# A change to a kernel

A Trainium2 kernel in raw Bass. Each change is traced through the code before it is run; then its result is given, and at the end why.

## The inputs

From the reference program:

~~~python
kernel_name = 'mk_xattn_seq_d4_seqx_r4_3a11d9'
~~~

The reference program's inputs, by name, type and shape:

~~~text
x: float32 [8, 112, 512]
ctx_1024: float32 [8, 375, 256]
pos_1xS: int32 [1, 112]
mask_BxS_ik0: int32 [8, 112]
mask_BxS2_bk0: bool [8, 375]
L0_xattn_ln_in_w: float32 [512]
L0_xattn_ln_post_attn_w: float32 [512]
L0_xattn_ln_post_cross_w: float32 [512]
L0_xattn_v_qkv: float32 [512, 1536]
L0_xattn_l_qkv: float32 [512, 1536]
L0_xattn_v_dense: float32 [512, 512]
L0_xattn_l_dense: float32 [512, 512]
L0_xattn_cq_w: float32 [512, 256]
L0_xattn_ckv_w: float32 [256, 512]
L0_xattn_cdense_w: float32 [256, 512]
L0_xattn_v_gate: float32 [512, 1376]
L0_xattn_v_up: float32 [512, 1376]
L0_xattn_v_down: float32 [1376, 512]
L0_xattn_l_gate: float32 [512, 1376]
L0_xattn_l_up: float32 [512, 1376]
L0_xattn_l_down: float32 [1376, 512]
L1_xattn_ln_q_g: float32 [512]
L1_xattn_ln_q_b: float32 [512]
L1_xattn_Wq: float32 [512, 1024]
L1_xattn_Wkv: float32 [256, 2048]
L1_xattn_Wo: float32 [1024, 512]
L1_xattn_attn_gate: float32 [1]
L1_xattn_ln_ff_g: float32 [512]
L1_xattn_ln_ff_b: float32 [512]
L1_xattn_W1: float32 [512, 2048]
L1_xattn_W2: float32 [2048, 512]
L1_xattn_ff_gate: float32 [1]
L2_xattn_W_mem: float32 [512, 256]
L2_xattn_W_gate: float32 [512, 1024]
L2_xattn_b_gate: float32 [512]
L2_xattn_norm_w: float32 [512]
L3_xattn_ln_q_g: float32 [512]
L3_xattn_ln_q_b: float32 [512]
L3_xattn_Wq: float32 [512, 1024]
L3_xattn_Wkv: float32 [256, 2048]
L3_xattn_Wo: float32 [1024, 512]
L3_xattn_attn_gate: float32 [1]
L3_xattn_ln_ff_g: float32 [512]
L3_xattn_ln_ff_b: float32 [512]
L3_xattn_W1: float32 [512, 2048]
L3_xattn_W2: float32 [2048, 512]
L3_xattn_ff_gate: float32 [1]
~~~

## The kernel

This version passes the check below. Parts that the changes do not touch are left out, as marked.

~~~python
from contextlib import ExitStack
import concourse.bass as bass
from concourse import mybir
F32 = mybir.dt.float32
F32R = mybir.dt.float32r
U8 = mybir.dt.uint8
I32 = mybir.dt.int32
ALU = mybir.AluOpType
ACT = mybir.ActivationFunctionType
AX_X = mybir.AxisListType.X
P = 128
SCRATCH = 1024
B, S, D = 8, 112, 512
T = B * S
HALF = T // 2
BPH = B // 2
KD = D // P
S2, CC, KEYS = 375, 256, 125
KC = CC // P
CH = S2 // KEYS
NH = 16
ITILES = 11
INNER = 1024
FF = 2048
BLOCKS = 8
SLOT = BLOCKS * P
RAW_RING = 3
# ... lines 28 to 34 stand in the diff
          ("kv1", 4), ("Wq1", 4), ("Wo1", 4), ("kv3", 4), ("ff1", 16), ("mem", 1), ("memT", 1), ("gate", 4),
          ("Wq3", 4), ("Wo3", 4), ("ff3", 16)]
STORED0 = {}
N_STORED = 0
# ... lines 39 to 42 left out
ETILES = 2 * ITILES
# ... lines 44 to 82 left out
VECS = ["L0_xattn_ln_in_w", "L0_xattn_ln_post_cross_w", "L0_xattn_ln_post_attn_w",
# ... lines 84 to 86 left out
C_ID, C_MEAN, C_ROT, C_COS, C_SIN, C_CAUSAL, C_POS, C_EVEN, C_ODD, C_H4, C_H8, C_END = (
    0, 128, 256, 384, 512, 640, 752, 753, 754, 755, 759, 767)
NORMS = [("rms", "L0_xattn_ln_in_w", None, 1e-6), ("rms", "L0_xattn_ln_post_cross_w", None, 1e-6),
         ("rms", "L0_xattn_ln_post_attn_w", None, 1e-6),
# ... lines 91 to 96 stand in the diff
        self.count = {"act": 0, "dve": 0}
        self.tiles = {}
        self.order = []
    def add(self, key, who):
        self.count[who] += 1
        self.tiles[key] = (self.n, who, self.count[who])
# ... lines 103 to 105 left out
class Attention:
    def __init__(self, name, nh, nk, group, outgroup, mask, k_heads, v_heads, sem):
        self.name, self.nh, self.nk, self.group, self.outgroup, self.mask = name, nh, nk, group, outgroup, mask
        self.chunks = 1 if nk <= P else CH
        self.kw = nk // self.chunks
        self.steps = B * nh
# ... lines 112 to 117 stand in the diff
        self.exped = sem(name + "_exped")
        self.recip = sem(name + "_recip")
        self.scaled = sem(name + "_scaled")
        self.turned = sem(name + "_turned")
        self.probs_out = sem(name + "_probs_out")
        self.summed = sem(name + "_summed")
        self.out = sem(name + "_out")
        self.k_high = sem(name + "_k_high")
        self.mask_in = [sem(f"{name}_mask_in{i}") for i in range(2)]
        self.masked = sem(name + "_masked")
def build(nc, xT, ctxF, ctxK, kmask, tt, ttT, pos, walls, vecs, gates, consts, outT):
    ctx = ExitStack()
    with ctx:
        place = [SCRATCH + 128]
        def at(name, shape, dt, offset):
            return nc.alloc_sbuf_tensor_at(name, shape, dt, offset=offset)
        def sb(name, shape, dt=F32):
            size = 1 if dt == U8 else 4
            for d in shape[1:]:
                size *= d
            offset = place[0]
            place[0] += -(-size // 32) * 32
            return at(name, shape, dt, offset)
# ... lines 141 to 153 left out
        nh_ = sb("nh", [P, KD, T], F32R)
# ... lines 155 to 178 left out
        mask8 = sb("mask8", [S, 2, S2], U8)
        maskf = sb("maskf", [S, 2, S2])
# ... lines 181 to 183 left out
        o_s = place[0]
# ... lines 185 to 188 left out
        o_n = place[0]
        sq = sb("sq", [P, 2, HALF])
        total = sb("total", [P, HALF])
        std = sb("std", [P, HALF])
        rstd = sb("rstd", [P, HALF])
# ... lines 194 to 199 left out
        sinT = sb("sinT", [P, S])
        gate_in = sb("gate_in", [P, 4])
        gate_t = sb("gate_t", [P, 4])
        o_p = place[0]
        pick = sb("pick", [P, S])
        onehot = at("onehot", [S, S], F32, o_p)
        nmin = sb("nmin", [S, NPROB])
        rsum = sb("rsum", [S, NPROB])
# ... lines 208 to 221 stand in the diff
        def pool_bank(n):
            return psum[:, n % POOL, :]
        def s_bank(s):
            return psum[0:S, 3 + s % 2, :]
        def t_bank(g):
            return psum[:, 5 + g % 2, :]
# ... lines 228 to 231 left out
        causal = cst[0:S, C_CAUSAL:C_CAUSAL + S]
# ... lines 233 to 262 left out
        chain = sem("chain")
# ... lines 264 to 267 left out
        sq_used = sem("sq_used")
        summed_up = sem("summed_up")
        std_used = sem("std_used")
        normed = sem("normed")
        centred = sem("centred")
        att_self = Attention("self", NH, S, 4, 4, "causal", 0, 0, sem)
        att_c0 = Attention("cross0", NH, S2, 1, 8, None, 8, 16, sem)
        att_1 = Attention("cross1", NH, S2, 1, 4, "keys", 2, 4, sem)
        att_2 = Attention("memory", 1, S2, 1, 1, None, 0, 0, sem)
        att_3 = Attention("cross3", NH, S2, 1, 4, "keys", 2, 4, sem)
# ... lines 278 to 282 left out
        turn_of = {key: i for i, key in enumerate(order)}
        ln_turn = {key: i for i, key in enumerate([o for o in order if NORMS[o[0]][0] == "ln"])}
        split_turn = {key: i for i, key in enumerate([o for o in order if o[0] != 5])}
        def norm_done(eng, nn, half, k=KD - 1):
            eng.wait_ge(normed, turn_of[nn, half] * KD + k + 1)
        def tile_done(eng, key):
            _, who, count = plan.tiles[key]
            eng.wait_ge(emptied[who], count)
# ... lines 291 to 294 left out
        def by_half(ms, mpc, hooks):
            seq = []
            for half in range(2):
                for m in range(ms):
                    seq.append(("tile", half, m, m // mpc))
                    seq += hooks.get((half, m), [])
            return seq
        def qk_order(hooks):
            seq = []
            for group in range(2):
                for half in range(2):
                    for m in range(4 * group, 4 * group + 4):
# ... lines 307 to 312 stand in the diff
                out.setdefault(key, []).append(("norm", nn, half, p))
            return out
        def both(*hooks):
            out = {}
            for h in hooks:
                for key, v in h.items():
                    out[key] = out.get(key, []) + v
            return out
        SEQ = {
            "qk": [("norm", 0, 0, "s"), ("norm", 0, 0, "v"), ("table",), ("norm", 0, 0, "f")] + qk_order(parts(0, 1, s=(0, 0, 0), v=(0, 0, 1), f=(0, 0, 1))),
# ... lines 323 to 346 stand in the diff
        HIDDEN = {"mlp": ETILES, "ff1": 16, "ff3": 16}
        hid0 = {"mlp": 0, "ff1": 2 * ETILES, "ff3": 2 * ETILES + 32}
        def hid_no(name, half, m):
# ... lines 350 to 352 left out
        X_OF_NORM = {1: "dense", 2: "cdense", 3: "mlp", 4: "Wo1", 7: "Wo3"}
        def x_ready(eng, nn, half, k):
# ... lines 355 to 360 left out
            elif nn == 3:
                eng.wait_ge(acc_used, mlp_out("mlp", half) + k + 1)
            elif nn == 1:
                eng.wait_ge(dense_done, half * KD + k + 1)
            else:
                tile_done(eng, (X_OF_NORM[nn], half, k))
        def norm_src(nn):
            return fused if nn == 5 else x
        RAW = [("qk",) + it[1:3] for it in SEQ["qk"] if it[0] == "tile"]
# ... lines 370 to 379 stand in the diff
            for part, shift in enumerate((first, second)):
                if (s - shift) % a.v_heads == 0:
                    out.append(("V", (s - shift) // a.v_heads, part))
            return [u for u in out if u[1] < a.steps // (a.k_heads if u[0] == "K" else a.v_heads)]
        def keys_of(a, i):
            return kk[:, i % a.k_slots] if i % a.k_slots < 2 else kk2
        def head_of(a, s):
            h = s % a.nh
# ... lines 388 to 390 left out
        def _(pe):
# ... lines 392 to 435 left out
                    n = begin_tile(("var", nn, half), "act")
# ... lines 437 to 446 left out
            def stage(name, rhs_of, nblocks, who, mpc, ready=None, nn=None):
                seq = SEQ[name]
                seen = set()
                key = (lambda it: (it[1], it[3])) if name == "gate" else (lambda it: (0, it[3]))
                last_use = {key(it): j for j, it in enumerate(seq) if it[0] == "tile"}
                for j, it in enumerate(seq):
# ... lines 453 to 461 left out
                    first, seen = half not in seen, seen | {half}
# ... lines 463 to 484 left out
            def mlp(name, nn):
# ... lines 486 to 510 left out
                items = SEQ[name]
                for j, it in enumerate(items):
# ... lines 513 to 517 left out
                    src = [(nh_[:, k, hcols(half)], nl_[:, k, hcols(half)]) for k in range(KD)]
# ... lines 519 to 533 left out
            def project(a, kind, i, part):
                heads = a.k_heads if kind == "K" else a.v_heads
                b, g = i * heads // NH, i * heads % NH // heads
                width = CC if a is att_c0 else INNER
                L = a.name[-1]
                both_w = (kv0h, kv0l) if a is att_c0 else (kvwh, kvwl)
                w = [t[:, 0:KC * 2 * width].rearrange("p (k n) -> p k n", k=KC) for t in both_w]
                c = [ctxh[:, b % 2], ctxl[:, b % 2]]
                pe.wait_ge(split_l, SPLIT_NO[0, "ctx" + L, b] + 1)
                if i == 0:
                    pe.wait_ge(split_l, SPLIT_NO[USES_OF["kv" + L][-1]] + 1)
                n = begin_tile((a.name, kind, i, part), "dve" if kind == "K" else "act")
                if kind == "K":
                    cols = slice(g * P, (g + 1) * P)
                    last = product3(pool_bank(n)[:, 0:376], [(w[0][:, k, cols], w[1][:, k, cols], c[0][:, k, :], c[1][:, k, :])
                                                             for k in range(KC)])
                else:
                    cols = slice(width + g * 2 * P, width + (g + 1) * 2 * P)
                    for j in ((0, 1), (2,))[part]:
                        keys = slice(j * KEYS, (j + 1) * KEYS)
                        last = product3(pool_bank(n)[0:KEYS, j % 2 * 2 * P:(j % 2 + 1) * 2 * P],
                                        [(c[0][:, k, keys], c[1][:, k, keys], w[0][:, k, cols], w[1][:, k, cols])
                                         for k in range(KC)])
                last.then_inc(tile_ready, 1)
            def scores(a, s):
# ... lines 559 to 567 left out
                if a.mask == "keys" and s % 8 == 0:
                    pe.wait_ge(split_l, SPLIT_NO[0, "q" + a.name[-1], s // 8] + 1)
                if a.k_heads and s % a.k_heads == 0:
                    tile_done(pe, (a.name, "K", s // a.k_heads, 0))
                if a is att_2:
                    if s >= 2:
                        pe.wait_ge(a.exped, s - 1)
                    product(s_bank(s)[:, 0:a.nk], [(hw[:, k, bcols(b)], ctxb[:, b % 2, k, 0:S2]) for k in range(KC)])\
# ... lines 576 to 582 stand in the diff
                    for t in (s, s + 1):
                        h = head_of(a, t)
                        if a is att_self:
                            rows = slice(32 * (h % 4), 32 * (h % 4) + 32)
                            q, k = qT[rows, h // 4, bcols(b)], kT[rows, h // 4, bcols(b)]
                        elif a is att_c0:
                            rows = slice(32 * (h % 8 // 2), 32 * (h % 8 // 2) + 32)
# ... lines 590 to 594 left out
                        if n == len(passes) - 1:
                            last.then_inc(a.scored, 1)
            def turn(a, s):
                g = s // a.group
                pe.wait_ge(a.scaled, s + 1)
                if g >= 2 and s % a.group == 0:
                    pe.wait_ge(a.probs_out, g - 1)
                for c in range(a.chunks):
                    o = (s % a.group + c) * S
                    last = nc.tensor.transpose(t_bank(g)[0:a.kw, o:o + S],
                                               probs[s % NPROB][:, c * a.kw:(c + 1) * a.kw], ident[0:S, 0:S])
                last.then_inc(a.turned, 1)
            def weigh(a, u):
                s0 = u * a.quad
                b, h0 = s0 // a.nh, s0 % a.nh
                p = s0 // a.outgroup
                pe.wait_ge(a.probs_out, (u + 1) * a.quad // a.group)
# ... lines 612 to 614 left out
                    tile_done(pe, (a.name, "V", s0 // a.v_heads, 1))
                if s0 % a.outgroup == 0 and p >= 1:
                    pe.wait_ge(a.out, p)
                if a is att_2:
# ... lines 619 to 624 left out
                    last.then_inc(a.summed, 1)
                    return
                if a is att_self:
# ... lines 628 to 632 left out
                    last.then_inc(a.summed, 1)
                    return
                for pair in ((0, 1), (2, 3)):
                    for c in range(CH):
                        for i in pair:
                            h = head_of(a, s0 + i)
                            pT = probsT[(s0 + i) % NTURN][0:KEYS, c * S:(c + 1) * S]
                            if a is att_c0:
                                o, w, ov, col = 32 * (h // 2 % 4), 32, 32 * (h // 2), h % 2
                            else:
                                o, w, ov, col = 64 * (h % 2), 64, 64 * (h % 4), h // 2 % 2
# ... lines 644 to 647 left out
                last.then_inc(a.summed, 1)
            def values(b, e, k):
                if k == 0:
                    begin_tile(("vproj", b, e), ("act", "dve")[e])
                n = plan.n - 1
                h_, l_ = chunk("v", 2 * e + k // 2)
                cols = slice((k % 2) * D, (k % 2) * D + D)
                out = pool_bank(n)[0:S, :]
                high, low = nh_[:, k, bcols(b)], nl_[:, k, bcols(b)]
                nc.tensor.matmul(out, high, h_[:, cols], start=(k == 0), stop=False)
                nc.tensor.matmul(out, high, l_[:, cols], start=False, stop=False)
                last = nc.tensor.matmul(out, low, h_[:, cols], start=False, stop=(k == KD - 1))
                if k == KD - 1:
                    last.then_inc(tile_ready, 1)
# ... lines 662 to 681 stand in the diff
            def rotate(i):
                pe.wait_ge(raw_qk, i + 1)
                n = begin_tile(("rot", i), "dve")
                nc.tensor.matmul(pool_bank(n)[:, 0:HALF], rot_w, scr[:, i % 2, :],
# ... lines 686 to 692 left out
            stage("dense", nhl, KD, ("dve", "dve"), 1,
                  ready=lambda half, m: pe.wait_ge(att_self.out, att_self.steps // 4))
# ... lines 695 to 698 left out
            stage("cdense", nhl, KC, ("dve",), 4, ready=lambda half, m: pe.wait_ge(att_c0.out, att_c0.steps // 8))
            mlp("mlp", 2)
            for L, a, nq, nf in ((1, att_1, 3, 4), (3, att_3, 6, 7)):
# ... lines 702 to 705 left out
                stage(f"Wo{L}", lambda half, i: (oh8[:, i, hcols(half)], ol8[:, i, hcols(half)]), 8, ("dve",), 1,
                      ready=lambda half, m, a=a: pe.wait_ge(a.out, a.steps // a.outgroup))
                mlp(f"ff{L}", nf)
                if L == 1:
                    stage("mem", lambda half, i: x[:, i, hcols(half)], KD, ("act",), 2,
                          ready=lambda half, m: pe.wait_ge(acc_used, mlp_out("ff1", half) + KD))
                    attention(att_2)
                    stage("memT", lambda half, i: pc[:, i, hcols(half)], KC, ("act",), 4,
                          ready=lambda half, m: pe.wait_ge(att_2.out, B))
# ... lines 715 to 717 left out
        def _(act):
            given = [0]
            def empty(key):
                n, who, count = plan.tiles[key]
                given[0] += 1
                assert who == "act" and count == given[0]
                act.wait_ge(tile_ready, n + 1)
# ... lines 725 to 732 stand in the diff
                        elif k < KD - 1:
                            act.wait_ge(centred, ln_turn[nn, half] * (KD - 1) + k + 1)
                        else:
                            tile_done(act, ("mean", nn, half))
                        if i >= 2:
                            act.wait_ge(sq_used, i - 1)
                        src = norm_src(nn)[:, k, hcols(half)] if kind == "rms" else xc[:, k, :]
                        nc.scalar.activation(sq[:, i % 2, :], src, ACT.Square).then_inc(sq_ready, 1)
                elif part == "v":
                    bank = empty(("var", nn, half))
                    if turn_of[nn, half] >= 1:
# ... lines 744 to 751 stand in the diff
                                                       bias=vec[:, VECS.index(bname), k:k + 1])
                        else:
                            ins = nc.scalar.copy(nh_[:, k, hcols(half)], xc[:, k, :])
                        ins.then_inc(nhigh, 1)
            def stage(name, each):
                for it in SEQ[name]:
                    if it[0] == "norm":
                        norm_part(*it[1:])
                    elif it[0] == "table":
                        for i, dst in enumerate((cosT, sinT)):
                            bank = empty(("table", i))
                            nc.scalar.copy(dst[:, :], bank[:, 0:S]).then_inc(emptied["act"], 1)
                    elif each:
                        each(it[1], it[2])
            def context(a, b):
                if a is att_2:
                    act.dma_start(ctxb[:, b % 2, :, 0:S2], ctxF[b]).then_inc(ctx2_in[b % 2], 16)
                elif a.mask == "keys":
                    if b >= 2:
                        act.wait_ge(a.masked, b - 1)
                    act.dma_start(mask8[:, b % 2, :], kmask[b].partition_broadcast(S)).then_inc(a.mask_in[b % 2], 16)
            def project(a, kind, i, part):
                if kind == "K":
                    n = plan.tiles[a.name, kind, i, part][0]
                    act.wait_ge(tile_ready, n + 1)
                    bank = pool_bank(n)
                    if i >= a.k_slots:
                        act.wait_ge(a.scored, a.k_heads * (i - a.k_slots + 1))
                    nc.scalar.copy(keys_of(a, i)[:, 0, :], bank[:, 0:376]).then_inc(a.k_high, 1)
                    return
                bank = empty((a.name, kind, i, part))
                if i >= 2:
                    act.wait_ge(a.summed, a.v_heads * (i - 1) // a.quad)
# ... lines 785 to 800 stand in the diff
                            values(s // NH + 1, s % NH // 8)
                        if a.mask == "keys" and s % NH == NH - 1 and s // NH + 2 < B:
# ... lines 803 to 819 stand in the diff
            for half in range(2):
                act.dma_start(x[:, :, hcols(half)], xT[:, :, hcols(half)]).then_inc(x_in[half], 16)
            act.dma_start(gate_in[:, :], gates.partition_broadcast(P)).then_inc(gate_in_s, 16)
# ... lines 823 to 828 left out
            def values(b, e):
                if e:
                    return
                bank = empty(("vproj", b, 0))
                if b >= 2:
                    tile_done(act, ("vproj", b - 2, 1))
                nc.scalar.activation(vtmp[:, b % 2, :], bank[0:S, :], ACT.Copy,
                                     scale=vmT[:, 0, b:b + 1]).then_inc(emptied["act"], 1)
# ... lines 837 to 877 left out
            for L, a in ((1, att_1), (3, att_3)):
# ... lines 879 to 893 left out
                if L == 1:
# ... lines 895 to 906 left out
                    def fgate(half, m):
# ... lines 908 to 911 left out
                        nc.scalar.activation(scr[:, i % 2, :], bank[:, 0:HALF], ACT.Sigmoid,
                                             bias=vec[:, VECS.index("L2_xattn_b_gate"), m:m + 1])\
# ... lines 914 to 916 left out
        def _(dve):
            given = [0]
            links = [0]
            def link(ins):
                links[0] += 1
                ins.then_inc(chain, 1)
                return links[0]
# ... lines 924 to 929 left out
            def sum_free(nn, half, what):
                j = sum_no[nn, half, what] - 2
                if j >= 0:
                    dve.wait_ge(tile_ready, plan.tiles[sums[j]][0] + 1)
            def norm_part(nn, half, part):
# ... lines 935 to 937 left out
                if part == "a":
                    sum_free(nn, half, "m")
                    x_ready(dve, nn, half, 0)
                    for k in range(1, KD):
                        x_ready(dve, nn, half, k)
                        ins = nc.vector.tensor_add(total[:, :], x[:, 0, cols] if k == 1 else total[:, :], x[:, k, cols])
# ... lines 944 to 953 stand in the diff
                        else:
# ... lines 955 to 978 stand in the diff
                            src = x[:, k, cols] if kind == "rms" else xc[:, k, :]
                            nc.vector.scalar_tensor_tensor(xc[:, k, :], src, w[:, k:k + 1], rstd[:, :],
                                                           ALU.mult, ALU.mult).then_inc(nraw, 1)
                        if k >= 1:
# ... lines 983 to 987 left out
                            else:
                                bias = vec[:, VECS.index(bname), j:j + 1]
                                ins = nc.vector.scalar_tensor_tensor(nl_[:, j, cols], xc[:, j, :], bias, high,
# ... lines 991 to 998 left out
            def residual(name, gate=None):
                def each(half, m):
# ... lines 1001 to 1004 left out
                    else:
                        ins = nc.vector.scalar_tensor_tensor(xs, bank[:, 0:HALF], gate_t[:, gate:gate + 1], xs,
# ... lines 1007 to 1009 left out
            def out_group(a, p):
                dve.wait_ge(a.summed, (p + 1) * a.outgroup // a.quad)
                s = p * a.outgroup
                b, h = s // a.nh, s % a.nh
                if a is att_2:
                    nc.vector.tensor_copy(pc[:, :, bcols(b)], pv_bank[:, 0:KC * S].rearrange("p (e s) -> p e s", e=KC))\
                        .then_inc(a.out, 1)
                    return
                if a.mask == "keys":
                    src = pv_bank[:, 0:2 * S].rearrange("p (t s) -> p t s", t=2)
                    high = oh8[:, h // 2:h // 2 + 2, bcols(b)]
                    dve.wait_ge(chain, link(nc.vector.tensor_copy(high, src)))
                    nc.vector.tensor_sub(ol8[:, h // 2:h // 2 + 2, bcols(b)], src, high.bitcast(F32)).then_inc(a.out, 1)
                    return
                t = h // a.outgroup
                src = pv_bank[:, 0:S]
                if a is att_c0:
                    src = pick[:, :]
                    dve.wait_ge(chain, link(nc.vector.tensor_scalar(src, pv_bank[:, 0:S], cst[:, C_EVEN:C_EVEN + 1], None,
                                                                    ALU.mult)))
                    dve.wait_ge(chain, link(nc.vector.scalar_tensor_tensor(src, pv_bank[:, S:2 * S], cst[:, C_ODD:C_ODD + 1],
                                                                           src, ALU.mult, ALU.add)))
                high, low = nh_[:, t, bcols(b)], nl_[:, t, bcols(b)]
                n = link(nc.vector.tensor_copy(high, src))
                dve.wait_ge(chain, n)
                nc.vector.tensor_sub(low, src, high.bitcast(F32)).then_inc(a.out, 1)
            def project(a, kind, i, part):
                if kind == "V":
                    return
                bank = empty((a.name, kind, i, part))
                dve.wait_ge(a.k_high, i + 1)
                own = keys_of(a, i)
                last = nc.vector.tensor_sub(own[:, 1, :], bank[:, 0:376], own[:, 0, :].bitcast(F32))
                last.then_inc(emptied["dve"], 1)
            def values(b, e):
                if not e:
                    return
                bank = empty(("vproj", b, 1))
# ... lines 1048 to 1094 stand in the diff
            nc.vector.memset(eps[:, 0:1], 1e-6).then_inc(eps_done, 1)
            nc.vector.memset(eps[:, 1:2], 1e-5).then_inc(eps_done, 1)
            posf = scr[0:S, 1, 0:S]
            wrap = scr[0:S, 2, 128:128 + S]
            dve.wait_ge(pos_in, 16)
            dve.wait_ge(cst_in, 16)
            dve.wait_ge(chain, link(nc.vector.tensor_copy(posf, scr[0:S, 3, 0:S].bitcast(I32))))
            dve.wait_ge(chain, link(nc.vector.tensor_scalar(wrap, posf, 0.0, float(S), ALU.is_lt, ALU.mult)))
            dve.wait_ge(chain, link(nc.vector.tensor_add(posf, posf, wrap)))
            dve.wait_ge(chain, link(nc.vector.tensor_scalar(wrap, posf, 0.0, float(S - 1), ALU.max, ALU.min)))
# ... lines 1105 to 1111 left out
            dve.wait_ge(chain, links[0])
            dve.wait_ge(chain, link(nc.vector.tensor_mul(vm[:, :, 0:S - 1], one[:, :, 0:S - 1], one[:, :, 1:S])))
# ... lines 1114 to 1117 left out
            dve.wait_ge(chain, link(nc.vector.tensor_scalar(ttf, tti2, 1.0, None, ALU.is_equal)))
            nc.vector.tensor_mul(vmT[:, 0, :], ttf[:, 0:B], ttf[:, B:2 * B]).then_inc(vmT_done, 1)
            dve.wait_ge(vmT_done, 1)
            nc.vector.tensor_scalar(vmT[:, 1, :], vmT[:, 0, :], -1.0, 1.0, ALU.mult, ALU.add).then_inc(vmT_done, 1)
            dve.wait_ge(vec_in, 16)
            def part_of(name, half, m, e, scale, out):
# ... lines 1124 to 1126 left out
                dve.wait_ge(chain, n)
                dve.sem_inc(emptied["dve"], 1)
# ... lines 1129 to 1185 left out
            def hidden(name, gate=None):
# ... lines 1187 to 1190 left out
                def each(half, m):
# ... lines 1192 to 1210 left out
                    if m == nt - 1:
                        dve.wait_ge(acc_step, g + 1)
                        for k in range(KD):
# ... lines 1214 to 1216 left out
                            else:
                                ins = nc.vector.scalar_tensor_tensor(xs, acc, gate_t[:, gate:gate + 1], xs,
# ... lines 1219 to 1243 left out
        def _(pool):
            def projected_all(a, b):
                return 1 + max(plan.tiles[a.name, "K", (b + 1) * NH // a.k_heads - 1, 0][0],
                               plan.tiles[a.name, "V", (b + 1) * NH // a.v_heads - 1, 1][0])
            def slot(u):
# ... lines 1249 to 1251 left out
                if name[:3] == "ctx":
# ... lines 1253 to 1259 left out
                    src = raw[:, n % RAW_RING, 0:KC * S2].rearrange("p (k n) -> p k n", k=KC)
# ... lines 1261 to 1276 left out
            def split_queries(u):
# ... lines 1278 to 1287 left out
                src, high = q1[:, 4 * g:4 * g + 4, bcols(b)], qd[:, i % 2]
# ... lines 1289 to 1302 left out
            for u in WORK:
# ... lines 1304 to 1312 left out
                src, high, low = slot(u)
# ... lines 1314 to 1323 left out
        def _(sp):
# ... lines 1325 to 1328 left out
            for n, (use, name, c) in enumerate(USES):
# ... lines 1330 to 1335 left out
                if name[:3] == "ctx":
                    src = ctxF[c].rearrange("p k n -> p (k n)")
# ... lines 1338 to 1344 left out
def kernel(**inputs):
# ... lines 1346 to 1348 left out
    def get(name):
        return np.asarray(inputs[name])
    def blocks(w, m):
        k_tiles = -(-w.shape[0] // P)
        out = np.zeros((k_tiles, P, P), w.dtype)
        part = w[:, m * P:(m + 1) * P]
# ... lines 1355 to 1379 left out
    for e, w in enumerate((vq, lq)):
        for j in range(2):
            part = w[2 * j * P:2 * (j + 1) * P, 2 * D:]
# ... lines 1383 to 1433 left out
    after = np.concatenate([types[1:], np.zeros_like(types[:1])])
# ... lines 1435 to 1456 left out
~~~

## The check

Each version is built for the chip and then run in the instruction-level simulator with its race detector on. The run must end, and the outputs must be finite and agree with the reference within bounds. A version can fail by a data race, a semaphore race, a deadlock, NaN or inf, wrong values, a read of memory that it has not written, or a refusal by the build. The simulator fills memory that was never written with NaN and refuses most reads of bytes that still belong to an earlier tile.

## Change 1, to the kernel above

~~~diff
--- before.py
+++ after.py
@@ -28,7 +28,8 @@
 RING = 4
 BIG = 3.4028234663852886e38
 LAG = 2
-NPROB = 3
+NPROB = 6
+NMASK = 4
 NTURN = 5
 POOL = 3
 STORED = [("qk", 8), ("v", 4), ("dense", 4), ("kv0", 1), ("cq", 1), ("cdense", 1), ("gu", 22), ("down", 11),
@@ -91,6 +92,7 @@
          ("ln", "L1_xattn_ln_q_g", "L1_xattn_ln_q_b", 1e-5), ("ln", "L1_xattn_ln_ff_g", "L1_xattn_ln_ff_b", 1e-5),
          ("rms", "L2_xattn_norm_w", None, 1e-6),
          ("ln", "L3_xattn_ln_q_g", "L3_xattn_ln_q_b", 1e-5), ("ln", "L3_xattn_ln_ff_g", "L3_xattn_ln_ff_b", 1e-5)]
+S_PART = {"s": range(KD), "s0": range(2), "s1": range(2, KD)}
 class PoolPlan:
     def __init__(self):
         self.n = 0
@@ -112,6 +114,7 @@
         self.k_heads, self.v_heads = k_heads, v_heads
         self.k_slots = 3 if mask == "keys" else 2
         self.quad = min(4, nh)
+        self.pair = min(2, nh)
         self.turn_w = max(group, self.chunks) * S
         self.scored = sem(name + "_scored")
         self.maxed = sem(name + "_maxed")
@@ -208,14 +211,15 @@
         rinv = sb("rinv", [S, NPROB])
         eps = sb("eps", [P, 2])
         o_a = place[0]
-        masked_t = sb("masked_t", [S, 2, S2])
+        masked_t = at("masked_t", [S, NMASK, S2], F32, o_s + 2 * 4 * 8 * S)
+        assert 2 * 4 * 8 * S + 4 * NMASK * S2 <= o_n - o_s
         probs_t = sb("probs_t", [S, NPROB, 376])
         hid_h = at("hid_h", [P, 2, HALF], F32R, o_a)
         hid_l = at("hid_l", [P, 2, HALF], F32R, o_a + 8 * HALF)
         vtmp = at("vtmp", [S, 2, D], F32, o_s)
         assert place[0] <= 229344, place[0]
         vS = vself[0:S, :].rearrange("p (b d) -> p b d", b=B)
-        masked_s = [masked_t[:, i, :] for i in range(2)]
+        masked_s = [masked_t[:, i, :] for i in range(NMASK)]
         probs = [probs_t[:, i, :] for i in range(NPROB)]
         probsT = [probsT_t[:, i, :] for i in range(NTURN)]
         psum = ctx.enter_context(nc.psum_tensor("psum", [P, 8, 512], F32))
@@ -307,6 +311,12 @@
                         seq.append(("tile", half, m, m))
                         seq += hooks.get((group, half, m), [])
             return seq
+        def spread(nn, half, first):
+            at_ = dict(s0=3, s1=4, v=5, r=6, f0=7, f1=8, f2=9, f3=10, f4=11)
+            if NORMS[nn][0] == "ln":
+                at_.update(a=1, m=2)
+            at_ = dict(sorted(at_.items(), key=lambda e: e[1]))
+            return parts(nn, half, **{p: (first, m) for p, m in at_.items()})
         def parts(nn, half, **at_):
             out = {}
             for p, key in at_.items():
@@ -323,24 +333,23 @@
             "dense": by_half(4, 1, parts(1, 0, s=(0, 3), v=(1, 0), f=(1, 1))),
             "cq": by_half(2, 2, parts(1, 1, s=(0, 0), v=(0, 1), f=(0, 1))),
             "cdense": by_half(4, 4, parts(2, 0, s=(1, 0), v=(1, 1), f=(1, 1))),
-            "mlp": by_half(ETILES, 1, both(parts(2, 1, s=(0, 0), v=(0, 1), f=(0, 2)),
-                                           parts(3, 0, a=(1, 1), m=(1, 2), s=(1, 3), v=(1, 4), f=(1, 5)))),
+            "mlp": by_half(ETILES, 1, both(spread(2, 1, 0), spread(3, 0, 1))),
             "Wq1": by_half(8, 2, parts(3, 1, a=(0, 0), m=(0, 1), s=(0, 2), v=(0, 3), f=(0, 4))),
             "Wo1": by_half(4, 1, parts(4, 0, a=(0, 3), m=(1, 0), s=(1, 0), v=(1, 1), f=(1, 2))),
-            "ff1": by_half(16, 1, parts(4, 1, a=(0, 0), m=(0, 1), s=(0, 2), v=(0, 3), f=(0, 4))),
+            "ff1": by_half(16, 1, spread(4, 1, 0)),
             "mem": by_half(2, 2, {}),
             "memT": by_half(4, 4, {}),
             "gate": by_half(4, 1, both(parts(5, 0, s=(0, 3), v=(1, 0), f=(1, 0)), parts(6, 0, a=(1, 1), m=(1, 2), s=(1, 2), v=(1, 3)))) +
             [("norm", 6, 0, "f")],
             "Wq3": by_half(8, 2, both(parts(5, 1, s=(0, 0), v=(0, 1), f=(0, 2)), parts(6, 1, a=(0, 3), m=(0, 4), s=(0, 4), v=(0, 5), f=(0, 6)))),
             "Wo3": by_half(4, 1, parts(7, 0, a=(0, 3), m=(1, 0), s=(1, 0), v=(1, 1), f=(1, 2))),
-            "ff3": by_half(16, 1, parts(7, 1, a=(0, 0), m=(0, 1), s=(0, 2), v=(0, 3), f=(0, 4))),
+            "ff3": by_half(16, 1, spread(7, 1, 0)),
         }
         sums, sum_no = [], {}
         for name in SEQ:
             for it in SEQ[name]:
-                if it[0] == "norm" and it[3] in "as":
-                    what = {"a": "m", "s": "v"}[it[3]]
+                if it[0] == "norm" and it[3] in ("a", "s", "s0"):
+                    what = {"a": "m", "s": "v", "s0": "v"}[it[3]]
                     sums.append(({"m": "mean", "v": "var"}[what], it[1], it[2]))
                     sum_no[it[1], it[2], what] = len(sums)
         MLPS = ["mlp", "ff1", "ff3"]
@@ -370,10 +379,10 @@
         def projected(a, s):
             if not a.k_heads:
                 return []
-            first = {att_c0: -4}.get(a, -1)
-            second = {att_c0: -1}.get(a, 1)
+            first = {att_c0: -4}.get(a, 1)
+            second = {att_c0: -1}.get(a, 2)
             if s == -1:
-                return [("K", i, 0) for i in range(a.k_slots - 1)] + [("V", 0, 0)] + ([("V", 0, 1)] if second < 0 else [])
+                return [("K", i, 0) for i in range(a.k_slots - 1)] + ([("V", 0, 0), ("V", 0, 1)] if second < 0 else [])
             out = []
             if s % a.k_heads == 0:
                 out.append(("K", s // a.k_heads + a.k_slots - 1, 0))
@@ -576,7 +585,7 @@
                         .then_inc(a.scored, 1)
                     return
                 if s >= 2:
-                    pe.wait_ge(a.maxed if a.mask else a.exped, s)
+                    pe.wait_ge(a.maxed, s)
                 wide = a.nk + a.nk % 2
                 passes = [(0, 0), (0, 1), (1, 0)] if a.k_heads else [(0, 0)]
                 for n, (i, j) in enumerate(passes):
@@ -662,20 +671,29 @@
                     if b == B - 1:
                         for c in (2 * e, 2 * e + 1):
                             chunk_last[(0, "v", c)] = (tile_ready, plan.n)
+            def finish(a, n):
+                pairs, wide = a.steps // a.pair, a.quad // a.pair
+                w = n - LAG - 1
+                if 0 <= w < pairs and w % wide == wide - 1:
+                    weigh(a, w // wide)
+                if 0 <= n - LAG < pairs:
+                    for s in range(a.pair * (n - LAG), a.pair * (n - LAG + 1)):
+                        turn(a, s)
             def attention(a):
-                for s in range(a.steps + LAG + 2):
-                    if s < a.steps:
-                        if a is att_2 or s % 2 == 0:
-                            scores(a, s)
-                        for unit in projected(a, s):
-                            project(a, *unit)
-                        if a is att_self and s % 2 == 0 and s // NH + 1 < B:
-                            values(s // NH + 1, s % NH // 8, s % 8 // 2)
-                    if 0 <= s - LAG < a.steps:
-                        turn(a, s - LAG)
-                    w = s - LAG - 1
-                    if 0 <= w < a.steps and w % a.quad == a.quad - 1:
-                        weigh(a, w // a.quad)
+                pairs = a.steps // a.pair
+                for n in range(pairs + LAG + 2):
+                    heads = range(a.pair * n, a.pair * n + a.pair)
+                    if a is not att_2:
+                        finish(a, n)
+                    if n < pairs:
+                        scores(a, heads[0])
+                        for s in heads:
+                            for unit in projected(a, s):
+                                project(a, *unit)
+                            if a is att_self and s % 2 == 0 and s // NH + 1 < B:
+                                values(s // NH + 1, s % NH // 8, s % 8 // 2)
+                    if a is att_2:
+                        finish(a, n)
             pe.wait_ge(cst_in, 16)
             def nhl(half, i):
                 return nh_[:, i, hcols(half)], nl_[:, i, hcols(half)]
@@ -725,8 +743,8 @@
                 return pool_bank(n)
             def norm_part(nn, half, part):
                 kind, wname, bname, e = NORMS[nn]
-                if part == "s":
-                    for k in range(KD):
+                if part in S_PART:
+                    for k in S_PART[part]:
                         i = turn_of[nn, half] * KD + k
                         if kind == "rms":
                             x_ready(act, nn, half, k)
@@ -744,8 +762,10 @@
                         act.wait_ge(std_used, turn_of[nn, half])
                     nc.scalar.activation(std[:, :], bank[:, 0:HALF], ACT.Sqrt,
                                          bias=eps[:, 0:1] if e == 1e-6 else eps[:, 1:2]).then_inc(emptied["act"], 1)
-                elif part == "f" and nn != 5:
-                    for k in range(KD):
+                elif part[0] == "f" and nn != 5:
+                    for k in range(KD) if part == "f" else [int(part[1])]:
+                        if k == KD:
+                            continue
                         act.wait_ge(nraw, split_turn[nn, half] * KD + k + 1)
                         if kind == "ln":
                             ins = nc.scalar.activation(nh_[:, k, hcols(half)], xc[:, k, :], ACT.Identity,
@@ -785,16 +805,34 @@
                 w = (2, 1)[part] * 2 * P
                 dst = v1[0:KEYS, i % 2, 2 * part:2 * part + (2, 1)[part], :]
                 nc.scalar.copy(dst.rearrange("p c n -> p (c n)"), bank[0:KEYS, 0:w]).then_inc(emptied["act"], 1)
+            def copies(a, n):
+                for t in range(a.pair * (n - LAG), a.pair * (n - LAG + 1)):
+                    if t < 0 or t % a.group < a.group - 1:
+                        continue
+                    g = t // a.group
+                    act.wait_ge(a.turned, t + 1)
+                    if g >= NTURN:
+                        act.wait_ge(a.summed, (g - NTURN) * a.group // a.quad + 1)
+                    w = max(a.group, a.chunks) * S
+                    nc.scalar.copy(probsT[g % NTURN][0:a.kw, 0:w], t_bank(g)[0:a.kw, 0:w]).then_inc(a.probs_out, 1)
+                    if a is att_2 and 3 <= g < B - 1:
+                        act.wait_ge(a.summed, g - 2)
+                        key_major(g + 1)
             def attention(a):
-                for s in range(a.steps + LAG):
-                    if s < a.steps:
+                pairs = a.steps // a.pair
+                for n in range(pairs + LAG):
+                    heads = range(a.pair * n, a.pair * n + a.pair)
+                    if a is not att_2:
+                        copies(a, n)
+                    for s in heads if n < pairs else ():
                         act.wait_ge(a.maxed, s + 1)
                         if s >= NPROB:
                             act.wait_ge(a.turned, s - NPROB + 1)
-                        src = masked_s[s % 2][:, 0:a.nk] if a.mask else s_bank(s)[:, 0:a.nk]
+                        src = s_bank(s)[:, 0:a.nk] if a is att_2 else masked_s[s % NMASK][:, 0:a.nk]
                         nc.scalar.activation(probs[s % NPROB][:, 0:a.nk], src, ACT.Exp, scale=-1.0,
                                              bias=nmin[:, s % NPROB:s % NPROB + 1],
                                              accum_out=rsum[:, s % NPROB:s % NPROB + 1]).then_inc(a.exped, 1)
+                    for s in heads if n < pairs else ():
                         for unit in projected(a, s):
                             project(a, *unit)
                         if a is att_self and s % 8 == 7 and s // NH + 1 < B:
@@ -803,17 +841,8 @@
                             context(a, s // NH + 2)
                         if a is att_2 and s + 2 < B:
                             context(a, s + 2)
-                    t = s - LAG
-                    if t >= 0 and t % a.group == a.group - 1:
-                        g = t // a.group
-                        act.wait_ge(a.turned, t + 1)
-                        if g >= NTURN:
-                            act.wait_ge(a.summed, (g - NTURN) * a.group // a.quad + 1)
-                        w = max(a.group, a.chunks) * S
-                        nc.scalar.copy(probsT[g % NTURN][0:a.kw, 0:w], t_bank(g)[0:a.kw, 0:w]).then_inc(a.probs_out, 1)
-                        if a is att_2 and 3 <= g < B - 1:
-                            act.wait_ge(a.summed, g - 2)
-                            key_major(g + 1)
+                    if a is att_2:
+                        copies(a, n)
             def key_major(b):
                 act.dma_start(ctxt[0:KEYS, b % 4, :], ctxK[b]).then_inc(ctxt_in[b % 4], 16)
             act.dma_start(vec[:, :, :], vecs).then_inc(vec_in, 16)
@@ -944,10 +973,11 @@
                         if k < KD - 1:
                             dve.wait_ge(chain, link(ins))
                     ins.then_inc(summed_up, 1)
-                elif part == "s":
-                    sum_free(nn, half, "v")
+                elif part in S_PART:
+                    if part != "s1":
+                        sum_free(nn, half, "v")
                     i = turn_of[nn, half] * KD
-                    for k in range(KD):
+                    for k in S_PART[part]:
                         dve.wait_ge(sq_ready, i + k + 1)
                         if k == 0:
                             ins = nc.vector.tensor_copy(total[:, :], sq[:, i % 2, :])
@@ -955,24 +985,28 @@
                             dve.wait_ge(sq_used, i + k)
                             ins = nc.vector.tensor_add(total[:, :], total[:, :], sq[:, (i + k) % 2, :])
                         ins.then_inc(sq_used, 1)
-                    dve.wait_ge(sq_used, i + KD)
-                    dve.sem_inc(summed_up, 1)
+                    if part != "s0":
+                        dve.wait_ge(sq_used, i + KD)
+                        dve.sem_inc(summed_up, 1)
                 elif part == "m":
                     bank = empty(("mean", nn, half))
                     for k in range(KD):
                         x_ready(dve, nn, half, k)
                         ins = nc.vector.tensor_sub(xc[:, k, :], x[:, k, cols], bank[:, 0:HALF])
                         ins.then_inc(centred if k < KD - 1 else emptied["dve"], 1)
-                elif part == "f":
-                    tile_done(dve, ("var", nn, half))
-                    nc.vector.reciprocal(rstd[:, :], std[:, :]).then_inc(std_used, 1)
-                    dve.wait_ge(std_used, turn_of[nn, half] + 1)
+                elif part[0] in "rf":
+                    if part in ("f", "r"):
+                        tile_done(dve, ("var", nn, half))
+                        nc.vector.reciprocal(rstd[:, :], std[:, :]).then_inc(std_used, 1)
+                        dve.wait_ge(std_used, turn_of[nn, half] + 1)
+                    if part == "r":
+                        return
                     if nn == 5:
                         for k in range(KD):
                             nc.vector.scalar_tensor_tensor(x[:, k, cols], fused[:, k, cols], w[:, k:k + 1],
                                                            rstd[:, :], ALU.mult, ALU.mult).then_inc(normed, 1)
                         return
-                    for k in range(KD + 1):
+                    for k in range(KD + 1) if part == "f" else [int(part[1])]:
                         if k < KD:
                             if kind == "rms":
                                 x_ready(dve, nn, half, k)
@@ -1048,47 +1082,52 @@
                 tile_done(dve, ("vproj", b, 0))
                 nc.vector.scalar_tensor_tensor(vS[:, b, :], bank[0:S, :], vmT[:, 1, b:b + 1], vtmp[:, b % 2, :],
                                                ALU.mult, ALU.add).then_inc(emptied["dve"], 1)
+            def smallest(a, s):
+                b, h = s // a.nh, s % a.nh
+                col = nmin[:, s % NPROB:s % NPROB + 1]
+                dve.wait_ge(a.scored, s + 1)
+                if s >= NMASK:
+                    dve.wait_ge(a.exped, s - NMASK + 1)
+                if a is att_2:
+                    nc.vector.tensor_reduce(col, s_bank(s)[:, 0:a.nk], AX_X, ALU.min).then_inc(a.maxed, 1)
+                    return
+                if a.mask == "keys" and h == 0:
+                    dve.wait_ge(a.mask_in[b % 2], 16 * (b // 2 + 1))
+                    nc.vector.tensor_scalar(maskf[:, b % 2, :], mask8[:, b % 2, :], -BIG, BIG,
+                                            ALU.mult, ALU.add).then_inc(a.masked, 1)
+                    dve.wait_ge(a.masked, b + 1)
+                m = {"causal": causal, "keys": maskf[:, b % 2, :], None: maskf[:, 0, :]}[a.mask]
+                nc.vector.tensor_tensor_reduce(out=masked_s[s % NMASK][:, 0:a.nk], in0=s_bank(s)[:, 0:a.nk],
+                                               in1=m, scale=1.0, scalar=BIG, op0=ALU.add, op1=ALU.min,
+                                               accum_out=col).then_inc(a.maxed, 1)
             def attention(a):
                 if a.nk == S2:
                     dve.wait_ge(chain, link(nc.vector.memset(probs_t[:, :, S2:S2 + 1], 0.0)))
-                wide = a.nk + a.nk % 2
-                for s in range(a.steps + LAG + 2):
-                    r = s - 1
-                    if 0 <= r < a.steps:
-                        dve.wait_ge(a.exped, r + 1)
-                        nc.vector.reciprocal(rinv[:, r % NPROB:r % NPROB + 1], rsum[:, r % NPROB:r % NPROB + 1])\
-                            .then_inc(a.recip, 1)
-                    if s < a.steps:
-                        b, h = s // a.nh, s % a.nh
-                        col = nmin[:, s % NPROB:s % NPROB + 1]
-                        dve.wait_ge(a.scored, s + 1)
-                        if a.mask:
-                            if a.mask == "keys" and h == 0:
-                                dve.wait_ge(a.mask_in[b % 2], 16 * (b // 2 + 1))
-                                nc.vector.tensor_scalar(maskf[:, b % 2, :], mask8[:, b % 2, :], -BIG, BIG,
-                                                        ALU.mult, ALU.add).then_inc(a.masked, 1)
-                                dve.wait_ge(a.masked, b + 1)
-                            if s >= 2:
-                                dve.wait_ge(a.exped, s - 1)
-                            m = causal if a.mask == "causal" else maskf[:, b % 2, :]
-                            nc.vector.tensor_tensor_reduce(out=masked_s[s % 2][:, 0:a.nk], in0=s_bank(s)[:, 0:a.nk],
-                                                           in1=m, scale=1.0, scalar=BIG, op0=ALU.add, op1=ALU.min,
-                                                           accum_out=col).then_inc(a.maxed, 1)
-                        else:
-                            nc.vector.tensor_reduce(col, s_bank(s)[:, 0:a.nk], AX_X, ALU.min).then_inc(a.maxed, 1)
-                    if 0 <= r < a.steps:
-                        dve.wait_ge(a.recip, r + 1)
+                if a is att_c0:
+                    dve.wait_ge(chain, link(nc.vector.memset(maskf[:, 0, :], 0.0)))
+                pairs, wide = a.steps // a.pair, a.nk + a.nk % 2
+                for n in range(pairs + LAG + 3):
+                    if n < pairs:
+                        for s in range(a.pair * n, a.pair * n + a.pair):
+                            smallest(a, s)
+                    late = range(a.pair * (n - 1), a.pair * n) if 0 < n <= pairs else ()
+                    if late:
+                        own = slice(late[0] % NPROB, late[0] % NPROB + a.pair)
+                        dve.wait_ge(a.exped, late[-1] + 1)
+                        nc.vector.reciprocal(rinv[:, own], rsum[:, own]).then_inc(a.recip, 1)
+                        dve.wait_ge(a.recip, n)
+                    for r in late:
                         pr = probs[r % NPROB][:, 0:wide]
                         nc.vector.tensor_scalar(pr, pr, rinv[:, r % NPROB:r % NPROB + 1], None, ALU.mult)\
                             .then_inc(a.scaled, 1)
-                    if a is att_self and 0 <= r < a.steps and r % 8 == 7 and r // NH + 1 < B:
-                        values(r // NH + 1, r % NH // 8)
-                    if 0 <= r < a.steps:
+                    for r in late:
+                        if a is att_self and r % 8 == 7 and r // NH + 1 < B:
+                            values(r // NH + 1, r % NH // 8)
                         for unit in projected(a, r):
                             project(a, *unit)
-                    w = s - LAG - 2
-                    if 0 <= w < a.steps and w % a.outgroup == a.outgroup - 1:
-                        out_group(a, w // a.outgroup)
+                    w = n - LAG - 2
+                    if 0 <= w < pairs and (w + 1) * a.pair % a.outgroup == 0:
+                        out_group(a, (w + 1) * a.pair // a.outgroup - 1)
             for t in (ctxh, ctxl):
                 for b in range(2):
                     nc.vector.memset(t[:, b, :, S2:S2 + 1].bitcast(F32), 0.0).then_inc(pad_done, 1)
~~~

### Trace

1. The hunks, in order.
 - Constants: NPROB 3→6, new NMASK=4.
 - S_PART splits the sum of squares.
 - Attention gains `pair`: 2, or 1 for att_2.
 - masked_t moves to `o_s + 2 * 4 * 8 * S` with four slots; probs_t has six.
 - `spread` puts norm parts s0, s1, v, r, f0..f4 at separate MLP tiles; `sums` accepts "s0".
 - `projected` shifts V units to heads +1 and +2 for att_1/att_3.
 - `scores` always waits on `maxed`.
 - PE, ACT and DVE attention loops go by pairs (`finish`, `copies`, `smallest`).
 - ACT and DVE norm parts follow the split.
 - att_c0 goes through maskf (zeroed) and masked_s.

2. Space. masked_t starts at 64·112 = 7168 bytes past o_s and takes 4·4·375 = 6000, ending at 13168; an assert bounds this by o_n. vtmp takes 2·512·4 = 4096 from o_s, so it stays clear. After o_a, 3008+4512 = 7520 bytes become 9024, a growth of 1504. The per-column tiles stay at 32 padded bytes. hid_h and hid_l take 7168, inside probs_t. The full total cannot be formed, since allocations are left out.

3. Whose bytes does masked_t now cover? The lines at o_s are left out; working tiles of the norm and rotation stages (scr, xc) are the likely owners. Suppose xc: its last ACT read is the `nhigh` copy. DVE needs that copy for the low part, and the first `smallest` waits `a.scored`, downstream of PE's use of nh. Afterwards DVE may rewrite xc only after `dve.wait_ge(a.exped, late[-1] + 1)` for the last pair. Suppose scr: the rotated q and k also precede `scored`. On either layout shown by its uses, the accesses are ordered.

4. Slots in `smallest`. Head 4 writes masked slot 0 after `exped` ≥ 1, so head 0's exp has read it; head 127 waits 124, covering head 123. nmin column s%6 was last read by exp s-6, covered too. Exp s waits `turned` ≥ s-5, which follows `scaled` of s-6, so probs, rsum and rinv slots are free. `own` starts at 0, 2 or 4 with width 2, so the six columns never wrap. `recip` now counts once per pair, and iteration n waits for n: exact.

5. PSUM. Scores for heads 2n and 2n+1 wait `maxed` ≥ 2n, so both banks 3 and 4 have been read. Exp formerly read the bank for att_c0; it now reads masked_s, so `maxed` suffices. att_2 still reads PSUM in exp and its `scores` keeps `pe.wait_ge(a.exped, s - 1)`. tensor_tensor_reduce has one PSUM input and one SBUF input, as the PSUM page of the Trainium skill requires for VectorE. No bank conflict appears here.

6. Can the pair loops deadlock? PE iteration n does weigh, turn of pair n-2, scores n, projects. Turn needs `scaled` of pair n-2: DVE iteration n-1, which needs scores n-1 and exp n-2. ACT iteration n copies pair n-2 before its exps, needing PE's turn in iteration n. Every dependency points to an earlier item.

7. Could the probsT ring of five stall? In att_c0 at n=6, copies handle heads 8 and 9. Head 9 needs summed ≥ (9-5)//4+1 = 2, which is weigh(1). PE does it at n=6 (w=3) before turning pair 4. weigh(1) needs eight copies, through head 7, made by ACT at n=5. Head 8 needs summed ≥ 1. This closes even at the tight point. For t_bank, turn(9) needs probs_out ≥ 8, also from ACT n=5.

8. Output bank. weigh(u) of att_1 waits `out` ≥ u. DVE emits group u-1 when w=2u-1, n=2u+3; PE weighs u at 2u+4. DVE iteration 2u+3 needs scores of pair 2u+3 and summed u, both earlier on PE. For att_c0 the pair is 4p+3 and 4p+4. For att_2, weigh(u) and out_group(u-1) both fall at n=u+3, and DVE's `smallest` there needs scores(u+3); PE issues att_2 scores before `finish`, so this closes.

9. Projections. att_1 starts with K0, K1; head 0 makes K2, head 1 V0 part 0, head 2 V0 part 1. Last V, unit 31, falls at heads 125 and 126, below 128. weigh(0) runs at n=4, after both parts. K i=n+2 overwrites i-3 after scored ≥ 2n. V i waits summed ≥ i-1; at V2, head 9, n=4, PE has weighed 0 at n=4 before projecting. Two tiles per iteration over three pool banks: the second needs the previous iteration's K emptied by DVE at n, whose prerequisite scores n PE has already issued. K for scores n is emptied by DVE at n-1.

10. The pool's release of ctx: `projected_all` moves from head 16b+13 to 16b+14, the same batch and before the next batch's first scores. The WORK order is left out; the shift is a single head and the next batch's K still comes from the other ctx slot.

11. att_self values: PE accumulates k=0..3 over four pairs with no other tile begun, so `plan.n - 1` holds. ACT empties at head 8j+7 in that iteration, DVE one later. Batch b+1 values are done by DVE iteration 8b+8 and first weighed at 8b+12.

12. Loop ends. PE runs n to pairs+3, so w reaches pairs-1 at pairs+2. DVE runs to pairs+4 and needs pairs+3. ACT runs to pairs+1, copying pair pairs-1. All heads are covered. In att_2 key_major(g+1) waits summed ≥ g-2, releasing ctxt of g-3.

13. maskf for att_c0 is zeroed and waited through `chain` before use; att_1 rewrites it at its first head, after every att_c0 exp. The probs_t pad column is zeroed in all six slots, and `wide` = 376 reads it. Does that memset hit hid bytes still read by PE? DVE has waited `acc_step` for the last down products before it leaves the MLP, so no.

14. Norm split. s0 on ACT does k 0,1; s1 does k 2,3 waiting sq_used, fed by DVE's s0. DVE's s1 continues `total` and alone raises `summed_up`, so the count per norm is unchanged. `r` makes rstd; f0 writes raw 0, f1 writes raw 1 and low 0, up to f4 writing low 3; ACT skips 4. nraw and nhigh counts match the unsplit form. The last part is at tile 11 of 16 or 22, before the half that consumes it. `spread` calls `parts` only after it is defined. turn_of precedes SEQ, so it does not filter on part names.

15. PE's own norm_part condition is left out. ACT and DVE take the sum tiles at "v" and "m", names that `spread` keeps; a test on "s" there would break, but nothing printed shows one.

16. Weighing. No printed line gives a race, a cycle or an unwritten read. The riskiest new access is masked_t over the o_s region; `a.scored` before it and `a.exped` after it close that. What remains is unprinted: the space total and PE's norm test. The forecast is a pass.

Verdict before the run: it passes the check (chance of passing: 79 in 100).

### Result

The version passed the check. It also gave the right result on a Trainium2 chip.

## Why change 1 passed

A near version deadlocked:

~~~text
DeadlockException: Deadlock detected!
simulate(): machine quiescent with 8 timeline(s) still parked — deadlock:
  Core 0: PE waits for DVE, DVE waits for PE.
  Core 0: PE is stuck at I-9933 (EventSemaphore, just before kernel.py:409): memory_out (Sem195) is 0 and must be >= 1. DVE I-23390 (TensorCopy, kernel.py:1038) would add 1, but comes 4 instructions after I-23383, where DVE is stuck; 7 more instructions would add to it.
  Core 0: DVE is stuck at I-23383 (EventSemaphore, just before kernel.py:1081): memory_scored (Sem187) is 4 and must be >= 5. PE I-9949 (Matmult, kernel.py:409) would add 1, but comes 13 instructions after I-9933, where PE is stuck; 3 more instructions would add to it.
[cut]
~~~

From that version to this one (the hunks that bear on the fault; 2 others are left out):

~~~diff
--- before.py
+++ after.py
@@ -672,14 +672,18 @@
                         for c in (2 * e, 2 * e + 1):
                             chunk_last[(0, "v", c)] = (tile_ready, plan.n)
+            def finish(a, n):
+                pairs, wide = a.steps // a.pair, a.quad // a.pair
+                w = n - LAG - 1
+                if 0 <= w < pairs and w % wide == wide - 1:
+                    weigh(a, w // wide)
+                if 0 <= n - LAG < pairs:
+                    for s in range(a.pair * (n - LAG), a.pair * (n - LAG + 1)):
+                        turn(a, s)
             def attention(a):
-                pairs, wide = a.steps // a.pair, a.quad // a.pair
+                pairs = a.steps // a.pair
                 for n in range(pairs + LAG + 2):
                     heads = range(a.pair * n, a.pair * n + a.pair)
-                    w = n - LAG - 1
-                    if 0 <= w < pairs and w % wide == wide - 1:
-                        weigh(a, w // wide)
-                    if 0 <= n - LAG < pairs:
-                        for s in heads:
-                            turn(a, s - LAG * a.pair)
+                    if a is not att_2:
+                        finish(a, n)
                     if n < pairs:
                         scores(a, heads[0])
@@ -689,4 +693,6 @@
                             if a is att_self and s % 2 == 0 and s // NH + 1 < B:
                                 values(s // NH + 1, s % NH // 8, s % 8 // 2)
+                    if a is att_2:
+                        finish(a, n)
             pe.wait_ge(cst_in, 16)
             def nhl(half, i):
~~~

The tightest place is att_2, where `pair`, `quad` and `outgroup` are all 1. PE's `weigh(a, 1)` falls at n=4 (w = n-LAG-1 = 1) and waits `a.out` ≥ 1. DVE emits `out_group` 0 when w = n-LAG-2 = 0, also n=4, but first runs `smallest(a, 4)`, which waits `a.scored` ≥ 5. Only `scores(a, 4)`, in PE's own iteration 4, supplies that.

The passing PE loop puts `if a is att_2: finish(a, n)` after `scores(a, heads[0])`, so the fifth score is issued before PE waits on `out`.

The near version ran weigh and turn first for every attention. Its message is this cycle: PE stuck with memory_out 0, needing 1; DVE stuck with memory_scored 4, needing 5; and PE's matmul I-9949 lies 13 instructions after the wait that holds PE.

The other attentions keep `finish` first. There `out_group` runs one DVE iteration before the `weigh` that waits for it: att_1 at n=2u+3 against 2u+4.

The deciding rule shows in the message: instructions on one engine's stream issue in order, so a wait must not precede the increment its partner needs before it can satisfy that wait. No run of the PE move without the two left-out hunks is shown; by the printed waits the PE move alone opens this cycle.

The trace in hindsight. Step 8 decided it: "both fall at n=u+3" and att_2's scores before `finish` name exactly the near version's cycle.

Step 1's "`scores` always waits on `maxed`" is false for att_2, which keeps `exped` (step 5 says so). Step 4's "`own` starts at 0, 2 or 4 with width 2" is false for att_2: width 1, starts 0 to 5. Step 6's "PE iteration n does weigh, turn of pair n-2, scores n" is false for att_2, which scores first. Its "ACT iteration n copies pair n-2 before its exps" is false for att_2 too, where `copies` comes after the exps.

Step 3 guessed the owner of the o_s bytes; steps 10, 13, 14 and 15 leaned on left-out lines (WORK, `acc_step`, `order`, PE's norm part), and the space total was open. The pass settles space and PE's norm test for the build and simulator.

To carry over. When a loop over heads is regrouped into pairs, recompute for every attention, the one with a group of one included, in which iteration each engine waits and increments; where both fall in the same iteration, check that the needed increment is issued before the wait.
